# A change to a kernel

A Trainium2 kernel in raw Bass for eight cores. Each change is traced through the code before it is run; then its result is given, and at the end why.

## The inputs

The reference program's inputs, by name, type and shape, before any split over the cores:

~~~text
L0_attn_x: float32 [8, 2048, 1024]
L0_attn_Wq: float32 [1024, 1024]
L0_attn_Wk: float32 [1024, 1024]
L0_attn_Wv: float32 [1024, 1024]
L0_attn_Wo: float32 [1024, 1024]
L0_attn_gamma: float32 [1024]
L0_attn_beta: float32 [1024]
L0_attn_Wg1: float32 [1024, 64]
L0_attn_Wg2: float32 [64, 1024]
L0_ffn_W: float32 [1024, 1024]
L0_ffn_b: float32 [1024]
L0_ffn_lora_down: float32 [4, 100]
L0_ffn_lora_up: float32 [50, 4]
L0_ffn_down_aux: float32 [100, 1024]
L0_ffn_up_aux: float32 [1024, 50]
~~~

## The kernel

This version passes the check below. Parts that the changes do not touch are left out, as marked.

~~~python
import numpy as np
import ml_dtypes
import concourse.bass as bass
import concourse.mybir as mybir
from concourse.bass_utils import run_bass_kernel_spmd
F32 = mybir.dt.float32
BF16 = mybir.dt.bfloat16
I32 = mybir.dt.int32
AF = mybir.ActivationFunctionType
ALU = mybir.AluOpType
T = 2048
E = 1024
H = 16
DH = 64
CH = 128
NCH = T // CH
NPAIR = H // 2
NTILE = T // 128
# ... lines 19 to 26 stand in the diff
def A(ten, row0, col0, dims, rowcount=None):
    stride = ten.shape[1]
    if rowcount is None:
        rowcount = ten.shape[0] - row0
    return bass.AP(ten, row0 * stride + col0, [[stride, rowcount]] + list(dims))
# ... lines 32 to 39 left out
def _consts():
# ... lines 41 to 63 left out
        lamcb[0:64, p * DH:(p + 1) * DH] = lamc[2 * p]
        lamcb[64:128, p * DH:(p + 1) * DH] = lamc[2 * p + 1]
# ... lines 66 to 115 stand in the diff
    dx = nc.dram_tensor("x", [T, E], F32, kind="ExternalInput").ap()
    dxt = nc.dram_tensor("xt", [NB * 128, 2048], F32, kind="ExternalInput").ap()
    dws = [nc.dram_tensor(n, [E, E], F32, kind="ExternalInput").ap()
# ... lines 119 to 133 left out
    off = {}
    def mk(name, shape, dt, at=None):
        nonlocal cur
        size = shape[1] * (2 if dt == BF16 else 4)
        if at is None:
            cur = (cur + 63) // 64 * 64
            at = cur
            cur += size
        off[name] = at
        return nc.alloc_sbuf_tensor_at(name, shape, dt, offset=at)
    WS = [mk(n, [128, 8192], BF16) for n in ("WQ", "WK", "WV", "WF", "WO")]
    WG1 = mk("WG1", [128, 1024], BF16)
    WG2 = mk("WG2", [128, 512], BF16)
    RING = [mk(f"RING{i}", [128, 1024], F32) for i in range(NRING)]
    XN = [mk(f"XN{i}", [128, 1024], BF16) for i in range(2)]
    XNT = [mk(f"XNT{i}", [128, 2048], BF16) for i in range(2)]
    QT = [mk(f"QT{i}", [128, 2048], BF16) for i in range(2)]
# ... lines 151 to 158 stand in the diff
    KTM = mk("KTM", [128, 1024], BF16)
# ... lines 160 to 166 stand in the diff
    LAMKB = mk("LAMKB", [128, 1024], BF16)
    LAMCB = mk("LAMCB", [128, 512], BF16)
    IDB = mk("IDB", [128, 128], BF16)
# ... lines 170 to 203 stand in the diff
    s_out = [sem(f"ring{i}_stored") for i in range(NRING)]
    s_last = sem("last_stored")
    s_id = sem("ident_loaded")
# ... lines 207 to 216 stand in the diff
    s_kv0 = sem("kv_zeroed")
# ... lines 218 to 224 stand in the diff
    s_ktm = sem("ktm_stored")
    s_o = sem("o_summed")
# ... lines 227 to 235 stand in the diff
    LOADS = [("x", t) for t in range(4)]
    LOADS += [("w", w, k) for w in (WQ, WK, WV, WF) for k in range(8)]
    LOADS += [("x", 4), ("x", 5)]
    LOADS += [("w", WO, k) for k in range(8)]
    for b in range(NB):
        LOADS += [("r", b, 0), ("r", b, 1)]
        if 2 * b + 7 < NTILE:
            LOADS += [("x", 2 * b + 6), ("x", 2 * b + 7)]
    RPOS = {e: n for n, e in enumerate(LOADS)}
    def loaded(e):
# ... lines 246 to 290 stand in the diff
            sp.wait_ge(s_res, 4 * b + 2 * h + 2)
            n = RPOS[("r", b, h)]
            sp.dma_start(out=dy[b * 128:(b + 1) * 128, h * 1024:(h + 1) * 1024],
                         in_=RING[n % NRING][:]).then_inc(s_out[n % NRING], 16)
        nout = [0] * NRING
        for n, e in enumerate(LOADS):
            i = n % NRING
            if n >= NRING:
                old = LOADS[n - NRING]
                if old[0] == "x":
                    sp.wait_ge(s_xn, old[1] + 1)
                elif old[0] == "r":
                    store(old[1], old[2])
# ... lines 304 to 310 stand in the diff
                src = dx[e[1] * 128:(e[1] + 1) * 128, :]
            elif e[0] == "r":
                src = dxt[e[1] * 128:(e[1] + 1) * 128, e[2] * 1024:(e[2] + 1) * 1024]
            else:
                src = dws[e[1]][e[2] * 128:(e[2] + 1) * 128, :]
            sp.dma_start(out=RING[i][:], in_=src).then_inc(s_ring[i], 16)
# ... lines 317 to 328 left out
        for c in range(2):
            for u in range(2):
                n = RPOS[("r", b, u)]
                sp.wait_ge(s_res, 4 * b + 2 * c + u + 1)
                sp.dma_start(
                    out=bass.AP(dy.tensor, b * 128 * 2048 + u * 1024 + c * 128,
                                [[2048, 128], [256, 4], [1, 128]]),
                    in_=A(RING[n % NRING], 0, c * 128, [[256, 4], [1, 128]])).then_inc(s_last, 16)
        for i in range(NRING):
            if nout[i]:
# ... lines 339 to 387 stand in the diff
                                  op0=ALU.mult).then_inc(s_half, 1)
            elif kind == "wf":
                k, h = st[1], st[2]
                dve.wait_ge(*loaded(("w", WF, k)))
# ... lines 392 to 414 stand in the diff
                    dve.wait_ge(s_m, 4 * 16)
                dve.wait_ge(s_s, 2 * g + w + 1)
                if g >= 1:
                    dve.wait_ge(s_o, g)
                dve.tensor_tensor(out=SAB[:, w * 1024:(w + 1) * 1024], in0=PS[:],
                                  in1=MASKT[:, w * 1024:(w + 1) * 1024],
# ... lines 421 to 453 stand in the diff
                dve.wait_ge(*summed(st))
# ... lines 455 to 461 stand in the diff
                c, u = st[1], st[2]
                n = 4 * (NB - 1) + 2 * c + u
# ... lines 464 to 490 stand in the diff
                for i in range(8):
                    act.wait_ge(s_u, 8 * w + i + 1)
                    act.activation(out=dst[i // 4][:, (i % 4) * 512:(i % 4 + 1) * 512],
                                   in_=BANK[i], func=AF.Silu).then_inc(s_ua, 1)
# ... lines 495 to 517 stand in the diff
                if kind == "Q" and u == 0:
# ... lines 519 to 576 stand in the diff
                    pe.wait_ge(*cast_done(w, k))
                    for i in range(8):
                        b, u = i // 4, i % 4
                        if k == 0 and w == WQ and u == 0:
                            pe.wait_ge(s_xte, 2 * b + 2)
                        if k == 0 and w != WQ:
                            pe.wait_ge(s_ua, 8 * (w - 1) + i + 1)
                        if w == WV:
                            c, n = u // 2, u % 2
                            mm = pe.matmul(
# ... lines 587 to 590 left out
                        else:
                            for j in range(2):
                                oc = 2 * u + j
                                mm = pe.matmul(
                                    BANK[i][:, j * 256:(j + 1) * 256],
                                    WS[w][:, k * 1024 + oc * 128:k * 1024 + (oc + 1) * 128],
                                    XNT[b][:, k * 256:(k + 1) * 256],
                                    start=(k == 0 and j == 0), stop=(k == 7 and j == 1))
                        if k == 7:
                            mm.then_inc(s_u, 1)
            elif kind == "lp":
# ... lines 602 to 620 stand in the diff
                b = st[1]
# ... lines 622 to 628 stand in the diff
            elif kind == "gd":
                b, d = st[1], st[2]
# ... lines 631 to 642 stand in the diff
                m0.then_inc(s_u, 1)
                m1.then_inc(s_u, 1)
            elif kind in ("Q", "K", "F", "O"):
                b, u = st[1], st[2]
                w = {"Q": WQ, "K": WK, "F": WF, "O": WO}[kind]
# ... lines 648 to 654 stand in the diff
                    pe.wait_ge(s_y, 2 * b + 2)
                if kind == "Q" and u == 0:
                    pe.wait_ge(s_xte, 2 * b + 2)
# ... lines 658 to 664 stand in the diff
                mm.then_inc(s_u, 1)
            elif kind == "V":
                b, u = st[1], st[2]
# ... lines 668 to 674 stand in the diff
                mm.then_inc(s_u, 1)
            elif kind == "OL":
                c, u = st[1], st[2]
                pe.wait_ge(*bank_free(st))
                pe.wait_ge(s_y, 2 * (NB - 1) + c + 1)
# ... lines 680 to 686 stand in the diff
                mm.then_inc(s_u, 1)
            elif kind == "s":
                g, w = st[1], st[2]
                b, c = g // 2, g % 2
# ... lines 691 to 697 stand in the diff
                    col = (4 * w + i) * 256 + c * 128
                    for r in range(2):
                        mm = pe.matmul(PS[:, r * 512 + i * 128:r * 512 + (i + 1) * 128],
                                       KT[b % 2][r * 64:(r + 1) * 64, col:col + 128],
# ... lines 702 to 719 left out
            elif kind == "sv":
# ... lines 721 to 724 left out
                for p in range(8):
                    for r in range(2):
                        col = (p // 4) * 1024 + r * 512 + (p % 4) * 128
                        mm = pe.matmul(PO[:, r * 512 + p * 64:r * 512 + (p + 1) * 64],
                                       SAB[:, col:col + 128],
                                       VO[b % 2][:, c * 1024 + (2 * p + r) * 64:
                                                 c * 1024 + (2 * p + r + 1) * 64],
                                       start=False, stop=(p == 7))
                mm.then_inc(s_o, 1)
# ... lines 734 to 759 stand in the diff
                for k in range(8):
                    cast(st[1], k)
            elif kind == "small":
                pool.wait_ge(s_c, 7 * 16)
                pool.tensor_copy(out=DAUXB[:], in_=DAUXL[:]).then_inc(s_sm, 1)
                pool.tensor_copy(out=LDB[:], in_=LDL[:]).then_inc(s_sm, 1)
                pool.tensor_copy(out=LUPB[:], in_=LUPL[:]).then_inc(s_sm, 1)
                for i in range(2):
                    pool.tensor_copy(out=A(WG1, 0, i * 64, [[128, 8], [1, 64]]),
                                     in_=A(WG1L, 0, 0, [[64, 8], [1, 64]])).then_inc(s_sm, 1)
                pool.tensor_copy(out=WG2[:], in_=WG2L[:]).then_inc(s_sm, 1)
# ... lines 771 to 777 stand in the diff
                if g == 0:
                    pool.wait_ge(s_m, 4 * 16)
                if g >= 2:
                    pool.wait_ge(s_o, g - 1)
                pool.tensor_tensor(out=A(QH[g % 2], 0, 0, [[128, 8], [1, 128]]),
# ... lines 783 to 800 stand in the diff
                                   op=ALU.add).then_inc(s_res, 1)
            elif kind == "OL":
# ... lines 803 to 809 stand in the diff
                                   op=ALU.add).then_inc(s_res, 1)
# ... lines 811 to 818 left out
def kernel(L0_attn_x, L0_attn_Wq, L0_attn_Wk, L0_attn_Wv, L0_attn_Wo,
# ... lines 820 to 847 left out
    xt = np.ascontiguousarray(
# ... lines 849 to 854 left out
~~~

## The check

Each version is built for the chip and then run in the instruction-level simulator with its race detector on. The run must end, and the outputs must be finite and agree with the reference within bounds. A version can fail by a data race, a semaphore race, a deadlock, NaN or inf, wrong values, a read of memory that it has not written, or a refusal by the build. The simulator fills memory that was never written with NaN and refuses most reads of bytes that still belong to an earlier tile. The race detector takes semaphore waits and drains, with what follows from them, as order. Queue order serves between TensorE's matmuls and transposes, except in the row-tile case below; on another engine it does not order a compute instruction's write after an earlier compute instruction's read, whatever the distance. It also counts as data races, when nothing orders them, two engines on one PSUM bank and 32-partition quadrant, reads included; two matmuls from different row tiles of one tiling mode into one bank and quadrant; and two Pool instructions in which different Q7 cores both read or both write the same 16 partitions, the cores being counted from each operand's start partition. A wait on an engine's compute instruction covers its earlier compute instructions. Most reads of SBUF or PSUM bytes last written under another tensor's name are refused, padding included.

## Change 1, to the kernel above

~~~diff
--- before.py
+++ after.py
@@ -19,8 +19,6 @@
 TB = 256
 NB = T // TB
 EPS = 1e-5
-SEED = float(0x5F3759DF)
-NEWTON = 3
 NRING = 8
 WQ, WK, WV, WF, WO = range(5)
 BF = np.dtype(ml_dtypes.bfloat16)
@@ -66,50 +64,69 @@
     return dict(
         maskt=maskt.astype(BF), lamqb=lamqb.astype(BF), lamkb=lamkb.astype(BF),
         lamcb=lamcb.astype(BF), identb=np.eye(128, dtype=BF))
+def block_steps(b, fill):
+    g, h, t = 2 * b, 2 * b + 1, 2 * b + 4
+    at = {i: [] for i in range(-1, 20)}
+    after_o = max(fill.index(("O", b - 1, 3)), 7)
+    after_f = fill.index(("F", b, 3))
+    at[-1] += [("t1", b), ("s", g, 0)]
+    at[0] += [("s", g, 1), ("kt", g)]
+    if b == 1:
+        at[1] += [("nt", 1)]
+        at[3] += [("gd", b, 0)]
+        at[4] += [("gd", b, 1)]
+    else:
+        at[1] += [("gd", b, 0)]
+        at[3] += [("gd", b, 1)]
+    at[2] += [("qkv", g), ("sv", g), ("kvm", g), ("ost", g), ("kvd", g + 1)]
+    if b == 1:
+        at[2] += [("y", 1)]
+    at[4] += [("qh", h)]
+    at[7] += [("no", g)]
+    at[after_o] += [("nt", g), ("s", h, 0)]
+    at[after_o + 1] += [("s", h, 1), ("kt", h), ("y", g)]
+    at[after_o + 2] += [("qkv", h)]
+    at[after_o + 3] += [("sv", h), ("kvm", h), ("ost", h), ("kvd", h + 1)]
+    if t < NTILE:
+        at[5] += [("xst", t)]
+        at[6] += [("xn", t), ("xst", t + 1)]
+        at[8] += [("xn", t + 1)]
+        at[max(after_f + 1, 14)] += [("xt", t)]
+        at[max(after_f + 2, 16)] += [("xt", t + 1)]
+    at[16] += [("no", h), ("qh", g + 2)]
+    at[17] += [("nt", h)]
+    at[18] += [("y", h)]
+    s = list(at[-1])
+    for i, u in enumerate(fill):
+        s.append(u)
+        s += at[i]
+    return s
 def make_steps():
-    s = []
-    for t in range(4):
-        s.append(("xst", t))
-    s += [("xn", 0), ("xn", 1), ("xt", 0), ("xn", 2), ("xt", 1), ("xn", 3), ("xt", 2), ("xt", 3)]
-    for w in (WQ, WK, WV):
-        s.append(("stream", w))
-    s += [("small",), ("lp", 0), ("lp", 1), ("lm", 0), ("lm", 1)]
-    s += [("t1", 0), ("gd", 0, 0), ("gd", 0, 1), ("pre", 0), ("s", 0, 0), ("wf", 0, 0), ("wf", 0, 1),
-          ("s", 0, 1), ("qkv", 0), ("kt", 0), ("wf", 1, 0), ("wf", 1, 1), ("sv", 0), ("kvm", 0),
-          ("pre", 1), ("wf", 2, 0), ("wf", 2, 1), ("s", 1, 0), ("no", 0), ("wf", 3, 0), ("wf", 3, 1),
-          ("s", 1, 1), ("qkv", 1), ("kt", 1), ("nt", 0), ("sv", 1), ("kvm", 1), ("wf", 4, 0),
-          ("wf", 4, 1), ("wf", 5, 0), ("wf", 5, 1), ("no", 1), ("wf", 6, 0), ("wf", 6, 1), ("nt", 1),
-          ("wf", 7, 0), ("wf", 7, 1), ("xst", 4), ("xn", 4), ("xst", 5), ("F", 0, 0), ("F", 0, 1),
-          ("xn", 5), ("F", 0, 2), ("F", 0, 3), ("xt", 4), ("xt", 5)]
+    s = [("xst", 0), ("xst", 1), ("xn", 0), ("xst", 2), ("xt", 0), ("xn", 1), ("xst", 3), ("xt", 1),
+         ("xn", 2), ("xt", 2), ("xn", 3), ("xt", 3)]
+    s += [("stream", WQ), ("small",), ("stream", WK), ("qh", 0), ("kvd", 0), ("stream", WV)]
+    s += [("lp", 0), ("lp", 1), ("t1", 0), ("s", 0, 0), ("lm", 0), ("lm", 1), ("gd", 0, 0),
+          ("s", 0, 1), ("kt", 0), ("gd", 0, 1), ("qkv", 0), ("wf", 0, 0), ("wf", 0, 1), ("sv", 0),
+          ("kvm", 0), ("ost", 0), ("kvd", 1), ("qh", 1), ("wf", 1, 0), ("wf", 1, 1), ("s", 1, 0),
+          ("wf", 2, 0), ("wf", 2, 1), ("wf", 3, 0), ("wf", 3, 1), ("s", 1, 1), ("kt", 1), ("no", 0),
+          ("wf", 4, 0), ("wf", 4, 1), ("nt", 0), ("qkv", 1), ("sv", 1), ("kvm", 1), ("ost", 1),
+          ("kvd", 2), ("qh", 2), ("y", 0), ("xst", 4), ("wf", 5, 0), ("wf", 5, 1), ("wf", 6, 0),
+          ("wf", 6, 1), ("xn", 4), ("xst", 5), ("wf", 7, 0), ("wf", 7, 1), ("xn", 5), ("F", 0, 0),
+          ("F", 0, 1), ("no", 1), ("F", 0, 2), ("F", 0, 3), ("xt", 4), ("xt", 5)]
     s += [("cast", WO, k) for k in range(8)]
-    for b in range(1, NB - 1):
-        g, h, t = 2 * b, 2 * b + 1, 2 * b + 4
-        more = t < NTILE
-        s += [("t1", b), ("pre", g), ("s", g, 0), ("Q", b + 1, 0), ("s", g, 1), ("qkv", g), ("kt", g),
-              ("gd", b, 0), ("Q", b + 1, 1), ("gd", b, 1), ("Q", b + 1, 2), ("sv", g), ("kvm", g),
-              ("Q", b + 1, 3), ("K", b + 1, 0), ("K", b + 1, 1), ("no", g), ("K", b + 1, 2),
-              ("K", b + 1, 3)]
-        s += [("O", b - 1, u) for u in range(4)]
-        s += [("nt", g), ("pre", h), ("F", b, 0), ("s", h, 0), ("F", b, 1), ("s", h, 1), ("qkv", h),
-              ("kt", h)]
-        if more:
-            s += [("xst", t), ("xn", t)]
-        s += [("F", b, 2), ("F", b, 3), ("sv", h), ("kvm", h)]
-        if more:
-            s += [("xt", t)]
-        s += [("V", b + 1, 0), ("V", b + 1, 1)]
-        if more:
-            s += [("xst", t + 1), ("xn", t + 1)]
-        s += [("no", h), ("V", b + 1, 2), ("nt", h), ("V", b + 1, 3)]
-        if more:
-            s += [("xt", t + 1)]
+    def four(kind, b):
+        return [(kind, b, u) for u in range(4)]
+    s += block_steps(1, four("Q", 2) + four("K", 2) + four("O", 0) + four("F", 1) + four("V", 2))
+    for b in range(2, NB - 1):
+        s += block_steps(b, four("O", b - 1) + four("F", b) + four("Q", b + 1) + four("K", b + 1)
+                         + four("V", b + 1))
     b = NB - 1
     g, h = 2 * b, 2 * b + 1
-    s += [("t1", b), ("pre", g), ("s", g, 0), ("O", b - 1, 0), ("s", g, 1), ("qkv", g), ("kt", g),
-          ("gd", b, 0), ("O", b - 1, 1), ("gd", b, 1), ("sv", g), ("kvm", g), ("pre", h), ("s", h, 0),
-          ("O", b - 1, 2), ("s", h, 1), ("qkv", h), ("no", g), ("O", b - 1, 3), ("sv", h),
-          ("F", b, 0), ("nt", g), ("F", b, 1), ("no", h), ("F", b, 2), ("F", b, 3),
-          ("OL", 0, 0), ("nt", h), ("OL", 0, 1), ("OL", 1, 0), ("OL", 1, 1)]
+    s += [("t1", b), ("s", g, 0), ("O", b - 1, 0), ("s", g, 1), ("kt", g), ("qkv", g), ("gd", b, 0),
+          ("O", b - 1, 1), ("gd", b, 1), ("sv", g), ("kvm", g), ("ost", g), ("qh", h), ("s", h, 0),
+          ("O", b - 1, 2), ("s", h, 1), ("no", g), ("O", b - 1, 3), ("F", b, 0), ("qkv", h),
+          ("sv", h), ("ost", h), ("nt", g), ("F", b, 1), ("y", g), ("F", b, 2), ("no", h),
+          ("OL", 0, 0), ("nt", h), ("F", b, 3), ("OL", 0, 1), ("y", h), ("OL", 1, 0), ("OL", 1, 1)]
     return s
 def build():
     nc = bass.Bass("TRN2", target_bir_lowering=False)
@@ -151,8 +168,8 @@
     KT = [mk(f"KT{i}", [128, 2048], BF16) for i in range(2)]
     VO = [mk(f"VO{i}", [128, 2048], BF16) for i in range(2)]
     G = mk("G", [128, 2048], BF16)
-    GG = mk("GG", [128, 2048], BF16)
-    BG = mk("BG", [128, 2048], BF16)
+    TH = mk("TH", [128, 2048], F32)
+    UN = mk("UN", [128, 1024], BF16)
     YT = mk("YT", [128, 2048], BF16)
     SAB = mk("SAB", [128, 2048], BF16)
     QH = [mk(f"QH{i}", [128, 1024], BF16) for i in range(2)]
@@ -160,7 +177,6 @@
     KVS = [mk(f"KVS{i}", [128, 512], BF16) for i in range(2)]
     KVD = mk("KVD", [128, 512], BF16)
     ON = mk("ON", [128, 1024], BF16)
-    TH = [mk(f"TH{i}", [128, 512], F32) for i in range(2)]
     SG = [mk(f"SG{i}", [128, 512], F32) for i in range(2)]
     MASKT = mk("MASKT", [128, 2048], BF16)
     LAMQB = mk("LAMQB", [128, 1024], BF16)
@@ -170,34 +186,32 @@
     T1 = mk("T1", [128, 256], BF16)
     COLS = mk("COLS", [128, 24], F32)
     HALF = mk("HALF", [128, 16], F32)
-    BST = mk("BST", [128, 12], F32)
-    MV = mk("MV", [128, 2], F32)
-    VE = mk("VE", [128, 2], F32)
-    TI = mk("TI", [128, 1], I32)
-    TN = mk("TN", [128, 1], F32)
-    RSX = [mk(f"RSX{i}", [128, 2], F32) for i in range(2)]
+    BSX = [mk(f"BSX{i}", [128, 12], F32) for i in range(2)]
+    BSO = [mk(f"BSO{i}", [128, 12], F32) for i in range(2)]
+    MVX = [mk(f"MVX{i}", [128, 2], F32) for i in range(2)]
+    RSX = [mk(f"RSX{i}", [128, 1], F32) for i in range(2)]
+    MVO = [mk(f"MVO{i}", [128, 2], F32) for i in range(2)]
     RSO = [mk(f"RSO{i}", [128, 2], F32) for i in range(2)]
+    VEX = [mk(f"VEX{i}", [128, 1], F32) for i in range(2)]
+    VEO = [mk(f"VEO{i}", [128, 1], F32) for i in range(2)]
+    EXPO = mk("EXPO", [128, 1], F32)
     LUPB = mk("LUPB", [4, 50], BF16)
     LDB = mk("LDB", [100, 4], BF16)
     LUPL = mk("LUPL", [4, 50], F32)
     LDL = mk("LDL", [100, 4], F32)
     assert cur <= 229344, f"sbuf over budget: {cur}"
-    WG1L = mk("WG1L", [128, 512], F32, at=off["TH0"])
-    WG2L = mk("WG2L", [128, 512], F32, at=off["TH1"])
+    WG1L = mk("WG1L", [128, 512], F32, at=off["TH"])
+    WG2L = mk("WG2L", [128, 512], F32, at=off["TH"] + 2048)
     DAUXL = mk("DAUXL", [100, 1024], F32, at=off["SG0"])
-    UAUXL = mk("UAUXL", [50, 1024], F32, at=off["BG"])
+    UAUXL = mk("UAUXL", [50, 1024], F32, at=off["TH"] + 4096)
     DAUXB = mk("DAUXB", [100, 1024], BF16, at=off["YT"])
     LPB = mk("LPB", [4, 1024], BF16, at=off["YT"] + 2048)
     UAUXB = mk("UAUXB", [50, 1024], BF16, at=off["G"])
     LMB = mk("LMB", [50, 1024], BF16, at=off["G"] + 2048)
-    PU = [nc.alloc_psum_tensor(f"pu{i}", [128, 512], F32) for i in range(2)]
+    PR = [nc.alloc_psum_tensor(f"pr{i}", [128, 512], F32) for i in range(4)]
     PS = nc.alloc_psum_tensor("ps", [128, 1024], F32)
-    PT = nc.alloc_psum_tensor("pt", [128, 512], F32)
-    PKV = nc.alloc_psum_tensor("pkv", [128, 512], F32)
     PO = nc.alloc_psum_tensor("po", [128, 1024], F32)
-    PTB = PT[:].bitcast(BF16)
-    BANK = [PU[0][:], PU[1][:], PS[:, 0:512], PS[:, 512:1024], PT[:], PKV[:],
-            PO[:, 0:512], PO[:, 512:1024]]
+    BANK = [p[:] for p in PR] + [PS[:, 0:512], PS[:, 512:1024], PO[:, 0:512], PO[:, 512:1024]]
     def sem(name):
         return nc.alloc_semaphore(name)
     s_ring = [sem(f"ring{i}_loaded") for i in range(NRING)]
@@ -207,10 +221,16 @@
     s_c = sem("small_loaded")
     s_m = sem("mask_loaded")
     s_half = sem("halves_ready")
-    s_dn = sem("dve_small_done")
+    s_bst = sem("bn_stats_done")
+    s_expo = sem("exponent_set")
+    s_xmv = sem("x_mean_var")
+    s_xve = sem("x_var_eps")
+    s_ove = sem("o_var_eps")
     s_xrs = sem("x_rstd")
     s_xn = sem("xn_ready")
-    s_t = sem("transposed")
+    s_xt = sem("xn_transposed")
+    s_kt = sem("k_transposed")
+    s_nt = sem("o_transposed")
     s_xte = sem("xnt_stored")
     s_cast = sem("w_cast")
     s_sm = sem("small_cast")
@@ -218,7 +238,6 @@
     s_u = sem("unit_summed")
     s_ua = sem("unit_stored_act")
     s_ud = sem("unit_stored_dve")
-    s_aff = sem("gate_affine")
     s_qh = sem("qh_scaled")
     s_s = sem("scores_summed")
     s_mk = sem("scores_masked")
@@ -227,9 +246,11 @@
     s_kvm = sem("kv_summed")
     s_kvd = sem("kv_decayed")
     s_kv = sem("kv_ready")
+    s_omv = sem("o_mean_var")
     s_ors = sem("o_rstd")
+    s_onm = sem("o_neg_mean_rstd")
     s_no = sem("o_normed")
-    s_ym = sem("y_scaled")
+    s_un = sem("o_affine")
     s_y = sem("y_ready")
     s_res = sem("residual_added")
     STEPS = make_steps()
@@ -246,45 +267,44 @@
         return s_ring[RPOS[e] % NRING], 16 * (RPOS[e] // NRING + 1)
     def slot(e):
         return RING[RPOS[e] % NRING]
-    UNITS = []
+    TURNS = []
     for st in STEPS:
-        if st[0] in ("Q", "K", "V", "F", "O", "OL", "lp", "lm", "wf", "t1"):
-            UNITS.append(st)
+        if st[0] in ("Q", "K", "V", "F", "O", "OL", "lp", "lm", "wf", "t1", "xt", "kt", "nt", "kvm"):
+            TURNS.append(st)
         elif st[0] == "gd":
-            UNITS += [st + (0,), st + (1,)]
-    UPOS = {u: n for n, u in enumerate(UNITS)}
-    BY_DVE = ("O", "OL", "wf")
-    STORED = {}
-    na, nd = 24, 0
-    for u in UNITS:
-        if u[0] in BY_DVE:
+            TURNS += [st + (0,), st + (1,)]
+    TURN = {u: n for n, u in enumerate(TURNS)}
+    OTHER = {"xt": s_xte, "kt": s_ktm, "nt": s_un, "kvm": s_kv}
+    SUM, EMPTIED = {}, {}
+    na, nd, nu = 24, 0, 24
+    for u in TURNS:
+        if u[0] in OTHER:
+            EMPTIED[u] = (OTHER[u[0]], u[1] + 1)
+            continue
+        nu += 1
+        SUM[u] = nu
+        if u[0] in ("O", "OL", "wf"):
             nd += 1
-            STORED[u] = (s_ud, nd)
+            EMPTIED[u] = (s_ud, nd)
         else:
             na += 1
-            STORED[u] = (s_ua, na)
+            EMPTIED[u] = (s_ua, na)
+    def bank(u):
+        return PR[TURN[u] % 4]
+    def bank16(u):
+        return PR[TURN[u] % 4][:].bitcast(BF16)
     def summed(u):
-        return s_u, 24 + UPOS[u] + 1
+        return s_u, SUM[u]
     def bank_free(u):
-        n = UPOS[u]
-        return STORED[UNITS[n - 2]] if n >= 2 else (s_ua, 17 + n)
+        n = TURN[u]
+        return EMPTIED[TURNS[n - 4]] if n >= 8 else (s_ua, 16 + n % 4 + 1)
     def stored(kind, b, u):
         if kind in "QKV" and b < 2:
             return s_ua, 8 * "QKV".index(kind) + 4 * b + u + 1
-        return STORED[(kind, b, u)]
-    TSTEPS = [st for st in STEPS if st[0] in ("xt", "kt", "nt")]
-    TPOS = {st: n for n, st in enumerate(TSTEPS)}
+        return EMPTIED[(kind, b, u)]
     CASTS = [(w, k) for w in (WQ, WK, WV, WO) for k in range(8)]
     def cast_done(w, k):
         return s_cast, CASTS.index((w, k)) + 1
-    def t_free(st):
-        n = TPOS[st]
-        if n == 0:
-            return None
-        if n == 4:
-            return s_ua, 21
-        kind, i = TSTEPS[n - 1]
-        return ({"xt": s_xte, "kt": s_ktm, "nt": s_ym}[kind], i + 1)
     def sp_program(sp):
         sp.dma_start(out=IDB[:], in_=didb).then_inc(s_id, 16)
         def store(b, h):
@@ -304,7 +324,7 @@
                     nout[i] += 1
                     sp.wait_ge(s_out[i], 16 * nout[i])
                 elif old[1] == WF:
-                    sp.wait_ge(*STORED[("wf", old[2], 1)])
+                    sp.wait_ge(*EMPTIED[("wf", old[2], 1)])
                 else:
                     sp.wait_ge(*cast_done(old[1], old[2]))
             if e[0] == "x":
@@ -339,49 +359,40 @@
                 sp.wait_ge(s_out[i], 16 * nout[i])
         sp.wait_ge(s_last, 64)
     def dve_program(dve):
-        dn = 0
-        def small(ins):
-            nonlocal dn
-            ins.then_inc(s_dn, 1)
-            dn += 1
-            dve.wait_ge(s_dn, dn)
-        def rstd(rs):
-            y = rs[:, 0:1]
-            small(dve.bn_aggr(out=MV[:], in_=BST[:]))
-            dve.tensor_scalar(out=VE[:, 1:2], in0=MV[:, 1:2], scalar1=EPS, scalar2=-0.5,
-                              op0=ALU.add, op1=ALU.mult)
-            small(dve.tensor_scalar(out=VE[:, 0:1], in0=MV[:, 1:2], scalar1=EPS, scalar2=None,
-                                    op0=ALU.add))
-            small(dve.tensor_scalar(out=TI[:], in0=VE[:, 0:1].bitcast(I32), scalar1=1, scalar2=None,
-                                    op0=ALU.logical_shift_right))
-            small(dve.tensor_scalar(out=y.bitcast(I32), in0=TI[:], scalar1=-1.0, scalar2=SEED,
-                                    op0=ALU.mult, op1=ALU.add))
-            for _ in range(NEWTON):
-                small(dve.scalar_tensor_tensor(out=TN[:], in0=y, scalar=VE[:, 1:2], in1=y,
-                                               op0=ALU.mult, op1=ALU.mult))
-                small(dve.scalar_tensor_tensor(out=y, in0=TN[:], scalar=1.5, in1=y,
-                                               op0=ALU.add, op1=ALU.mult))
-            return dve.scalar_tensor_tensor(out=rs[:, 1:2], in0=MV[:, 0:1], scalar=-1.0, in1=y,
-                                            op0=ALU.mult, op1=ALU.mult)
-        def x_stats(t):
-            dve.wait_ge(*loaded(("x", t)))
-            src = slot(("x", t))
-            dve.bn_stats(out=BST[:, 0:6], in_=src[:, 0:512])
-            small(dve.bn_stats(out=BST[:, 6:12], in_=src[:, 512:1024]))
-            if t >= 2:
-                dve.wait_ge(s_xn, t - 1)
-            rstd(RSX[t % 2]).then_inc(s_xrs, 1)
-        def o_stats(g):
-            dve.wait_ge(s_o, g + 1)
-            dve.bn_stats(out=BST[:, 0:6], in_=PO[:, 0:512])
-            small(dve.bn_stats(out=BST[:, 6:12], in_=PO[:, 512:1024]))
-            if g >= 2:
-                dve.wait_ge(s_no, g - 1)
-            rstd(RSO[g % 2]).then_inc(s_ors, 1)
+        nst = 0
+        def mean_var(lo, hi, bst, mv):
+            nonlocal nst
+            dve.bn_stats(out=bst[:, 0:6], in_=lo)
+            dve.bn_stats(out=bst[:, 6:12], in_=hi).then_inc(s_bst, 1)
+            nst += 1
+            dve.wait_ge(s_bst, nst)
+            return dve.bn_aggr(out=mv[:], in_=bst[:])
         for st in STEPS:
             kind = st[0]
             if kind == "xst":
-                x_stats(st[1])
+                t = st[1]
+                src = slot(("x", t))
+                dve.wait_ge(*loaded(("x", t)))
+                if t >= 2:
+                    dve.wait_ge(s_xmv, t - 1)
+                    dve.wait_ge(s_xn, t - 1)
+                mean_var(src[:, 0:512], src[:, 512:1024], BSX[t % 2], MVX[t % 2]).then_inc(s_xmv, 1)
+            elif kind == "xn":
+                t = st[1]
+                dve.wait_ge(s_xmv, t + 1)
+                dve.wait_ge(s_xrs, t + 1)
+                if t >= 2:
+                    dve.wait_ge(s_xt, t - 1)
+                dve.tensor_scalar(out=XN[t % 2][:], in0=slot(("x", t))[:],
+                                  scalar1=MVX[t % 2][:, 0:1], scalar2=RSX[t % 2][:],
+                                  op0=ALU.subtract, op1=ALU.mult).then_inc(s_xn, 1)
+            elif kind == "ost":
+                g = st[1]
+                dve.wait_ge(s_o, g + 1)
+                if g >= 2:
+                    dve.wait_ge(s_omv, g - 1)
+                    dve.wait_ge(s_onm, g - 1)
+                mean_var(PO[:, 0:512], PO[:, 512:1024], BSO[g % 2], MVO[g % 2]).then_inc(s_omv, 1)
             elif kind == "small":
                 dve.wait_ge(s_c, 7 * 16)
                 dve.tensor_scalar(out=HALF[:], in0=COLS[:, 8:24], scalar1=0.5, scalar2=None,
@@ -392,23 +403,7 @@
                 dve.wait_ge(*summed(st))
                 dve.tensor_tensor(out=WS[WF][:, k * 1024 + h * 512:k * 1024 + (h + 1) * 512],
                                   in0=slot(("w", WF, k))[:, h * 512:(h + 1) * 512],
-                                  in1=PU[UPOS[st] % 2][:], op=ALU.add).then_inc(s_ud, 1)
-            elif kind == "gd":
-                b, d = st[1], st[2]
-                if b == 0 and d == 0:
-                    dve.wait_ge(s_half, 1)
-                for r in range(2):
-                    dve.wait_ge(*STORED[("gd", b, d, r)])
-                    for i in range(2):
-                        oc = 4 * d + 2 * i + r
-                        for half, dst in ((0, GG), (8, BG)):
-                            ins = dve.tensor_scalar(
-                                out=dst[:, oc * 256:(oc + 1) * 256],
-                                in0=TH[r][:, i * 256:(i + 1) * 256],
-                                scalar1=HALF[:, half + oc:half + oc + 1],
-                                scalar2=HALF[:, half + oc:half + oc + 1],
-                                op0=ALU.mult, op1=ALU.add)
-                    ins.then_inc(s_aff, 1)
+                                  in1=bank(st)[:], op=ALU.add).then_inc(s_ud, 1)
             elif kind == "s":
                 g, w = st[1], st[2]
                 if g == 0 and w == 0:
@@ -421,33 +416,29 @@
                                   op=ALU.mult).then_inc(s_mk, 1)
             elif kind == "kt":
                 g = st[1]
-                dve.wait_ge(s_t, TPOS[st] + 1)
+                dve.wait_ge(s_kt, g + 1)
                 if g >= 1:
                     dve.wait_ge(s_kvm, g)
-                dve.tensor_tensor(out=KTM[:], in0=PTB, in1=LAMKB[:],
+                dve.tensor_tensor(out=KTM[:], in0=bank16(st), in1=LAMKB[:],
                                   op=ALU.mult).then_inc(s_ktm, 1)
             elif kind == "kvm":
                 g = st[1]
                 dve.wait_ge(s_kvm, g + 1)
                 dve.wait_ge(s_kvd, g + 1)
-                dve.tensor_tensor(out=KVS[(g + 1) % 2][:], in0=KVD[:], in1=PKV[:],
+                dve.tensor_tensor(out=KVS[(g + 1) % 2][:], in0=KVD[:], in1=bank(st)[:],
                                   op=ALU.add).then_inc(s_kv, 1)
-                o_stats(g)
-            elif kind == "sv" and st[1] == NCH - 1:
-                o_stats(NCH - 1)
-            elif kind == "nt":
+            elif kind == "y":
                 g = st[1]
                 b, c = g // 2, g % 2
-                dve.wait_ge(s_t, TPOS[st] + 1)
-                dve.wait_ge(s_aff, 4 * b + 4)
+                dve.wait_ge(s_un, g + 1)
+                dve.wait_ge(*EMPTIED[("gd", b, 1, 1)])
                 if b >= 1 and c == 0:
                     dve.wait_ge(*summed(("O", b - 1, 3)))
-                y = A(YT, 0, c * 128, [[256, 8], [1, 128]])
-                dve.tensor_tensor(out=y, in0=PTB, in1=A(GG, 0, c * 128, [[256, 8], [1, 128]]),
-                                  op=ALU.mult).then_inc(s_ym, 1)
-                dve.wait_ge(s_ym, g + 1)
-                dve.tensor_tensor(out=y, in0=y, in1=A(BG, 0, c * 128, [[256, 8], [1, 128]]),
-                                  op=ALU.add).then_inc(s_y, 1)
+                dve.scalar_tensor_tensor(
+                    out=A(YT, 0, c * 128, [[256, 8], [1, 128]]),
+                    in0=A(TH, 0, c * 128, [[256, 8], [1, 128]]), scalar=1.0,
+                    in1=A(UN, 0, 0, [[128, 8], [1, 128]]),
+                    op0=ALU.add, op1=ALU.mult).then_inc(s_y, 1)
             elif kind == "O":
                 b, u = st[1], st[2]
                 n = 4 * b + u
@@ -455,7 +446,7 @@
                 dve.wait_ge(*stored("F", b, u))
                 if n >= 2:
                     dve.wait_ge(s_res, n - 1)
-                dve.tensor_tensor(out=SG[n % 2][:], in0=PU[UPOS[st] % 2][:],
+                dve.tensor_tensor(out=SG[n % 2][:], in0=bank(st)[:],
                                   in1=G[:, u * 512:(u + 1) * 512],
                                   op=ALU.mult).then_inc(s_ud, 1)
             elif kind == "OL":
@@ -464,27 +455,17 @@
                 dve.wait_ge(*summed(st))
                 dve.wait_ge(*stored("F", NB - 1, 2 * u + 1))
                 dve.wait_ge(s_res, n - 1)
-                dve.tensor_tensor(out=SG[n % 2][:], in0=PU[UPOS[st] % 2][:],
+                dve.tensor_tensor(out=SG[n % 2][:], in0=bank(st)[:],
                                   in1=A(G, 0, u * 1024 + c * 128, [[256, 4], [1, 128]]),
                                   op=ALU.mult).then_inc(s_ud, 1)
     def act_program(act):
-        def store_v(dst, b, u, bank):
-            act.activation(out=VO[b % 2][:, u * 512:(u + 1) * 512], in_=bank,
-                           func=AF.Silu).then_inc(s_ua, 1)
         for st in STEPS:
             kind = st[0]
-            if kind == "xn":
+            if kind == "xt":
                 t = st[1]
-                act.wait_ge(s_xrs, t + 1)
-                if t >= 2:
-                    act.wait_ge(s_t, TPOS[("xt", t - 2)] + 1)
-                act.activation(out=XN[t % 2][:], in_=slot(("x", t))[:], func=AF.Identity,
-                               bias=RSX[t % 2][:, 1:2], scale=RSX[t % 2][:, 0:1]).then_inc(s_xn, 1)
-            elif kind == "xt":
-                t = st[1]
-                act.wait_ge(s_t, TPOS[st] + 1)
+                act.wait_ge(s_xt, t + 1)
                 act.activation(out=A(XNT[t // 2 % 2], 0, t % 2 * 128, [[256, 8], [1, 128]]),
-                               in_=PTB, func=AF.Copy).then_inc(s_xte, 1)
+                               in_=bank16(st), func=AF.Copy).then_inc(s_xte, 1)
             elif kind == "stream":
                 w = st[1]
                 dst = (QT, KT, VO)[w]
@@ -495,23 +476,26 @@
             elif kind == "lp":
                 act.wait_ge(*summed(st))
                 act.activation(out=LPB[0:4, st[1] * 512:(st[1] + 1) * 512],
-                               in_=PU[UPOS[st] % 2][0:4, :], func=AF.Copy).then_inc(s_ua, 1)
+                               in_=bank(st)[0:4, :], func=AF.Copy).then_inc(s_ua, 1)
             elif kind == "lm":
                 act.wait_ge(*summed(st))
                 act.activation(out=LMB[0:50, st[1] * 512:(st[1] + 1) * 512],
-                               in_=PU[UPOS[st] % 2][0:50, :], func=AF.Copy).then_inc(s_ua, 1)
+                               in_=bank(st)[0:50, :], func=AF.Copy).then_inc(s_ua, 1)
             elif kind == "t1":
                 act.wait_ge(*summed(st))
-                act.activation(out=T1[:], in_=PU[UPOS[st] % 2][:, 0:256],
+                act.activation(out=T1[:], in_=bank(st)[:, 0:256],
                                func=AF.Copy).then_inc(s_ua, 1)
             elif kind == "gd":
                 b, d = st[1], st[2]
+                if b == 0 and d == 0:
+                    act.wait_ge(s_sm, 7)
+                if b >= 1 and d == 0:
+                    act.wait_ge(s_y, 2 * b)
                 for r in range(2):
                     act.wait_ge(*summed(st + (r,)))
-                    if 4 * b + 2 * d >= 2:
-                        act.wait_ge(s_aff, 4 * b + 2 * d + r - 1)
-                    act.activation(out=TH[r][:], in_=PU[UPOS[st + (r,)] % 2][:], func=AF.Tanh,
-                                   scale=0.5).then_inc(s_ua, 1)
+                    act.activation(out=A(TH, 0, (4 * d + r) * 256, [[512, 2], [1, 256]]),
+                                   in_=A(bank(st + (r,)), 0, 0, [[256, 2], [1, 256]]),
+                                   func=AF.Tanh, scale=0.5).then_inc(s_ua, 1)
             elif kind in ("Q", "K"):
                 b, u = st[1], st[2]
                 act.wait_ge(*summed(st))
@@ -519,58 +503,74 @@
                     act.wait_ge(s_qh, 2 * b - 2)
                 dst = QT if kind == "Q" else KT
                 act.activation(out=dst[b % 2][:, u * 512:(u + 1) * 512],
-                               in_=PU[UPOS[st] % 2][:], func=AF.Silu).then_inc(s_ua, 1)
+                               in_=bank(st)[:], func=AF.Silu).then_inc(s_ua, 1)
             elif kind == "V":
                 b, u = st[1], st[2]
                 act.wait_ge(*summed(st))
                 act.activation(out=VO[b % 2][:, u * 512:(u + 1) * 512],
-                               in_=PU[UPOS[st] % 2][:], func=AF.Silu).then_inc(s_ua, 1)
+                               in_=bank(st)[:], func=AF.Silu).then_inc(s_ua, 1)
             elif kind == "F":
                 b, u = st[1], st[2]
                 act.wait_ge(*summed(st))
                 if b >= 1:
-                    act.wait_ge(*STORED[("O", b - 1, u)])
+                    act.wait_ge(*EMPTIED[("O", b - 1, u)])
                 if b == 0 and u == 0:
                     act.wait_ge(s_c, 7 * 16)
                 for i in range(2):
                     oc = 2 * u + i
                     ins = act.activation(out=G[:, oc * 256:(oc + 1) * 256],
-                                         in_=PU[UPOS[st] % 2][:, i * 256:(i + 1) * 256],
+                                         in_=bank(st)[:, i * 256:(i + 1) * 256],
                                          func=AF.Silu, bias=COLS[:, oc:oc + 1])
                 ins.then_inc(s_ua, 1)
             elif kind == "no":
                 g = st[1]
-                act.wait_ge(s_ors, g + 1)
+                act.wait_ge(s_onm, g + 1)
                 if g >= 1:
-                    act.wait_ge(s_t, TPOS[("nt", g - 1)] + 1)
+                    act.wait_ge(s_nt, g)
                 act.activation(out=ON[:], in_=A(PO, 0, 0, [[64, 8], [512, 2], [1, 64]]),
                                func=AF.Identity, bias=RSO[g % 2][:, 1:2],
                                scale=RSO[g % 2][:, 0:1]).then_inc(s_no, 1)
+            elif kind == "nt":
+                g = st[1]
+                act.wait_ge(s_nt, g + 1)
+                if g == 0:
+                    act.wait_ge(s_half, 1)
+                if g >= 1:
+                    act.wait_ge(s_y, g)
+                for f in range(8):
+                    ins = act.activation(out=UN[:, f * 128:(f + 1) * 128],
+                                         in_=bank16(st)[:, f * 128:(f + 1) * 128],
+                                         func=AF.Identity, bias=HALF[:, 8 + f:9 + f],
+                                         scale=HALF[:, f:f + 1])
+                ins.then_inc(s_un, 1)
     def pe_program(pe):
-        def transposes(src, n, step):
+        def transposes(st, src):
             for f in range(8):
-                mm = pe.matmul(PTB[:, f * 128:(f + 1) * 128], src(f), IDB[:],
+                mm = pe.matmul(bank16(st)[:, f * 128:(f + 1) * 128], src(f), IDB[:],
                                start=(f == 0), stop=(f == 7), is_transpose=True)
-            mm.then_inc(s_t, 1)
+            return mm
         for st in STEPS:
             kind = st[0]
-            if kind in TPOS_KINDS and t_free(st):
-                pe.wait_ge(*t_free(st))
             if kind == "xt":
                 t = st[1]
                 if t == 0:
                     pe.wait_ge(s_id, 16)
+                if t >= 4:
+                    pe.wait_ge(*bank_free(st))
                 pe.wait_ge(s_xn, t + 1)
-                transposes(lambda f: XN[t % 2][:, f * 128:(f + 1) * 128], t, st)
+                transposes(st, lambda f: XN[t % 2][:, f * 128:(f + 1) * 128]).then_inc(s_xt, 1)
             elif kind == "kt":
                 g = st[1]
                 b, c = g // 2, g % 2
+                pe.wait_ge(*bank_free(st))
                 pe.wait_ge(*stored("K", b, 3))
-                transposes(lambda f: KT[b % 2][:, f * 256 + c * 128:f * 256 + (c + 1) * 128], g, st)
+                transposes(st, lambda f: KT[b % 2][:, f * 256 + c * 128:f * 256 + (c + 1) * 128]
+                           ).then_inc(s_kt, 1)
             elif kind == "nt":
                 g = st[1]
+                pe.wait_ge(*bank_free(st))
                 pe.wait_ge(s_no, g + 1)
-                transposes(lambda f: ON[:, f * 128:(f + 1) * 128], g, st)
+                transposes(st, lambda f: ON[:, f * 128:(f + 1) * 128]).then_inc(s_nt, 1)
             elif kind == "stream":
                 w = st[1]
                 for k in range(8):
@@ -602,19 +602,19 @@
                 h = st[1]
                 pe.wait_ge(*bank_free(st))
                 pe.wait_ge(s_sm, 7)
-                pe.matmul(PU[UPOS[st] % 2][0:4, :], LDB[:], DAUXB[:, h * 512:(h + 1) * 512],
+                pe.matmul(bank(st)[0:4, :], LDB[:], DAUXB[:, h * 512:(h + 1) * 512],
                           start=True, stop=True).then_inc(s_u, 1)
             elif kind == "lm":
                 h = st[1]
                 pe.wait_ge(*bank_free(st))
-                pe.wait_ge(*STORED[("lp", h)])
-                pe.matmul(PU[UPOS[st] % 2][0:50, :], LUPB[:], LPB[:, h * 512:(h + 1) * 512],
+                pe.wait_ge(*EMPTIED[("lp", h)])
+                pe.matmul(bank(st)[0:50, :], LUPB[:], LPB[:, h * 512:(h + 1) * 512],
                           start=True, stop=True).then_inc(s_u, 1)
             elif kind == "wf":
                 k, h = st[1], st[2]
                 pe.wait_ge(*bank_free(st))
-                pe.wait_ge(*STORED[("lm", k // 4)])
-                pe.matmul(PU[UPOS[st] % 2][:], LMB[:, k * 128:(k + 1) * 128],
+                pe.wait_ge(*EMPTIED[("lm", k // 4)])
+                pe.matmul(bank(st)[:], LMB[:, k * 128:(k + 1) * 128],
                           UAUXB[:, h * 512:(h + 1) * 512],
                           start=True, stop=True).then_inc(s_u, 1)
             elif kind == "t1":
@@ -622,7 +622,7 @@
                 pe.wait_ge(*bank_free(st))
                 pe.wait_ge(s_xte, 2 * b + 2)
                 for k in range(8):
-                    mm = pe.matmul(PU[UPOS[st] % 2][:, 0:256], WG1[:, k * 128:(k + 1) * 128],
+                    mm = pe.matmul(bank(st)[:, 0:256], WG1[:, k * 128:(k + 1) * 128],
                                    XNT[b % 2][:, k * 256:(k + 1) * 256],
                                    start=(k == 0), stop=(k == 7))
                 mm.then_inc(s_u, 1)
@@ -631,12 +631,12 @@
                 u0, u1 = st + (0,), st + (1,)
                 pe.wait_ge(*bank_free(u0))
                 pe.wait_ge(*bank_free(u1))
-                pe.wait_ge(*STORED[("t1", b)])
+                pe.wait_ge(*EMPTIED[("t1", b)])
                 for i in range(2):
-                    m0 = pe.matmul(PU[UPOS[u0] % 2][:, i * 256:(i + 1) * 256],
+                    m0 = pe.matmul(bank(u0)[:, i * 256:(i + 1) * 256],
                                    WG2[0:64, (2 * d + i) * 128:(2 * d + i + 1) * 128], T1[0:64, :],
                                    start=(i == 0), stop=(i == 1), tile_position=(0, 0))
-                    m1 = pe.matmul(PU[UPOS[u1] % 2][:, i * 256:(i + 1) * 256],
+                    m1 = pe.matmul(bank(u1)[:, i * 256:(i + 1) * 256],
                                    WG2[64:128, (2 * d + i) * 128:(2 * d + i + 1) * 128],
                                    T1[64:128, :],
                                    start=(i == 0), stop=(i == 1), tile_position=(64, 0))
@@ -648,7 +648,7 @@
                 src = YT if kind == "O" else XNT[b % 2]
                 pe.wait_ge(*bank_free(st))
                 if kind == "F" and b == 0 and u == 0:
-                    pe.wait_ge(*STORED[("wf", 7, 1)])
+                    pe.wait_ge(*EMPTIED[("wf", 7, 1)])
                 if kind == "O" and b == 0 and u == 0:
                     pe.wait_ge(*cast_done(WO, 7))
                 if kind == "O" and u == 0:
@@ -658,7 +658,7 @@
                 for j in range(2):
                     oc = 2 * u + j
                     for k in range(8):
-                        mm = pe.matmul(PU[UPOS[st] % 2][:, j * 256:(j + 1) * 256],
+                        mm = pe.matmul(bank(st)[:, j * 256:(j + 1) * 256],
                                        WS[w][:, k * 1024 + oc * 128:k * 1024 + (oc + 1) * 128],
                                        src[:, k * 256:(k + 1) * 256],
                                        start=(j == 0 and k == 0), stop=(j == 1 and k == 7))
@@ -668,7 +668,7 @@
                 c, n = u // 2, u % 2
                 pe.wait_ge(*bank_free(st))
                 for k in range(8):
-                    mm = pe.matmul(PU[UPOS[st] % 2][:],
+                    mm = pe.matmul(bank(st)[:],
                                    XNT[b % 2][:, k * 256 + c * 128:k * 256 + (c + 1) * 128],
                                    WS[WV][:, k * 1024 + n * 512:k * 1024 + (n + 1) * 512],
                                    start=(k == 0), stop=(k == 7))
@@ -680,7 +680,7 @@
                 for j in range(4):
                     oc = 4 * u + j
                     for k in range(8):
-                        mm = pe.matmul(PU[UPOS[st] % 2][:, j * 128:(j + 1) * 128],
+                        mm = pe.matmul(bank(st)[:, j * 128:(j + 1) * 128],
                                        WS[WO][:, k * 1024 + oc * 128:k * 1024 + (oc + 1) * 128],
                                        YT[:, k * 256 + c * 128:k * 256 + (c + 1) * 128],
                                        start=(j == 0 and k == 0), stop=(j == 3 and k == 7))
@@ -691,7 +691,7 @@
                 pe.wait_ge(*stored("Q", b, 2 * w + 1))
                 pe.wait_ge(*stored("K", b, 2 * w + 1))
                 if g == 0 and w == 0:
-                    pe.wait_ge(s_ua, 20)
+                    pe.wait_ge(s_ua, 22)
                 else:
                     pe.wait_ge(s_mk, 2 * g + w)
                 for i in range(4):
@@ -734,26 +734,24 @@
             elif kind == "kvm":
                 g = st[1]
                 b, c = g // 2, g % 2
+                pe.wait_ge(*bank_free(st))
                 pe.wait_ge(s_ktm, g + 1)
-                if g == 0:
-                    pe.wait_ge(s_ua, 22)
-                else:
-                    pe.wait_ge(s_kv, g)
                 for p in range(8):
                     for r in range(2):
                         h = 2 * p + r
-                        mm = pe.matmul(PKV[r * 64:(r + 1) * 64, p * 64:(p + 1) * 64],
+                        mm = pe.matmul(bank(st)[r * 64:(r + 1) * 64, p * 64:(p + 1) * 64],
                                        KTM[:, h * 64:(h + 1) * 64],
                                        VO[b % 2][:, c * 1024 + h * 64:c * 1024 + (h + 1) * 64],
                                        start=(p == 0), stop=(p == 7), tile_position=(0, 64 * r))
                 mm.then_inc(s_kvm, 1)
-    TPOS_KINDS = ("xt", "kt", "nt")
     def pool_program(pool):
         def cast(w, k):
             pool.wait_ge(*loaded(("w", w, k)))
             pool.tensor_copy(out=WS[w][:, k * 1024:(k + 1) * 1024],
                              in_=slot(("w", w, k))[:]).then_inc(s_cast, 1)
         pool.memset(KVS[0][:], 0.0).then_inc(s_kv0, 1)
+        pool.memset(EXPO[:], -0.5).then_inc(s_expo, 1)
+        pool.wait_ge(s_expo, 1)
         for st in STEPS:
             kind = st[0]
             if kind == "stream":
@@ -771,7 +769,31 @@
                 pool.tensor_copy(out=UAUXB[:], in_=UAUXL[:]).then_inc(s_sm, 1)
             elif kind == "cast":
                 cast(st[1], st[2])
-            elif kind == "pre":
+            elif kind == "xst":
+                t = st[1]
+                pool.wait_ge(s_xmv, t + 1)
+                if t >= 2:
+                    pool.wait_ge(s_xn, t - 1)
+                pool.tensor_scalar(out=VEX[t % 2][:], in0=MVX[t % 2][:, 1:2], scalar1=EPS,
+                                   scalar2=None, op0=ALU.add).then_inc(s_xve, 1)
+                pool.wait_ge(s_xve, t + 1)
+                pool.tensor_tensor(out=RSX[t % 2][:], in0=VEX[t % 2][:], in1=EXPO[:],
+                                   op=ALU.pow).then_inc(s_xrs, 1)
+            elif kind == "ost":
+                g = st[1]
+                pool.wait_ge(s_omv, g + 1)
+                if g >= 2:
+                    pool.wait_ge(s_no, g - 1)
+                pool.tensor_scalar(out=VEO[g % 2][:], in0=MVO[g % 2][:, 1:2], scalar1=EPS,
+                                   scalar2=None, op0=ALU.add).then_inc(s_ove, 1)
+                pool.wait_ge(s_ove, g + 1)
+                pool.tensor_tensor(out=RSO[g % 2][:, 0:1], in0=VEO[g % 2][:], in1=EXPO[:],
+                                   op=ALU.pow).then_inc(s_ors, 1)
+                pool.wait_ge(s_ors, g + 1)
+                pool.tensor_scalar(out=RSO[g % 2][:, 1:2], in0=MVO[g % 2][:, 0:1],
+                                   scalar1=RSO[g % 2][:, 0:1], scalar2=-1.0,
+                                   op0=ALU.mult, op1=ALU.mult).then_inc(s_onm, 1)
+            elif kind == "qh" and st[1] < NCH:
                 g = st[1]
                 b, c = g // 2, g % 2
                 pool.wait_ge(*stored("Q", b, 3))
@@ -783,18 +805,19 @@
                                    in0=A(QT[b % 2], 0, c * 128, [[256, 8], [1, 128]]),
                                    in1=A(LAMQB, 0, 0, [[128, 8], [1, 128]]),
                                    op=ALU.mult).then_inc(s_qh, 1)
+            elif kind == "kvd" and st[1] < NCH - 1:
+                g = st[1]
                 if g == 0:
                     pool.wait_ge(s_kv0, 1)
                 else:
                     pool.wait_ge(s_kv, g)
-                if g < NCH - 1:
-                    pool.tensor_tensor(out=KVD[:], in0=KVS[g % 2][:], in1=LAMCB[:],
-                                       op=ALU.mult).then_inc(s_kvd, 1)
+                pool.tensor_tensor(out=KVD[:], in0=KVS[g % 2][:], in1=LAMCB[:],
+                                   op=ALU.mult).then_inc(s_kvd, 1)
             elif kind == "O":
                 b, u = st[1], st[2]
                 n = 4 * b + u
                 e = ("r", b, u // 2)
-                pool.wait_ge(*STORED[st])
+                pool.wait_ge(*EMPTIED[st])
                 pool.wait_ge(*loaded(e))
                 acc = slot(e)[:, (u % 2) * 512:(u % 2 + 1) * 512]
                 pool.tensor_tensor(out=acc, in0=acc, in1=SG[n % 2][:],
@@ -803,7 +826,7 @@
                 c, u = st[1], st[2]
                 n = 4 * (NB - 1) + 2 * c + u
                 e = ("r", NB - 1, u)
-                pool.wait_ge(*STORED[st])
+                pool.wait_ge(*EMPTIED[st])
                 pool.wait_ge(*loaded(e))
                 acc = A(slot(e), 0, c * 128, [[256, 4], [1, 128]])
                 pool.tensor_tensor(out=acc, in0=acc, in1=A(SG[n % 2], 0, 0, [[128, 4], [1, 128]]),
~~~

### Trace

1. Hunks in order.
 - Constants: SEED and NEWTON go.
 - `make_steps` is rewritten with `block_steps`; "pre" splits into "qh" and "kvd", and "ost" and "y" are new.
 - SBUF: GG, BG and the two-tile TH go; a [128, 2048] F32 TH and UN come; small statistics tiles change. Load overlays move into TH.
 - PSUM: PU, PT and PKV become four ring banks PR; `BANK` becomes PR0-3, the halves of PS, the halves of PO.
 - Semaphores: s_t splits into s_xt, s_kt, s_nt; s_dn, s_aff, s_ym go; s_bst, s_expo, s_xmv, s_xve, s_ove, s_omv, s_onm, s_un come.
 - `TURNS`, `EMPTIED`, `bank`, `bank_free` replace UNITS, STORED, t_free.
 - DVE: statistics, xn and y. ACT: xt, gd, nt. PE: transposes and kvm move to ring banks. Pool: rstd by `pow`, qh, kvd.

2. Space. GG and BG (8192 bytes) and the old TH (4096) go; TH (8192) and UN (2048) come, plus a few hundred bytes of columns at 64-byte rounding. The total shrinks. `UAUXL` at `off["TH"] + 4096` takes 4096 bytes and ends exactly at TH's 8192. PSUM is 4 + 2 + 2 = 8 banks, which the Trainium skill's PSUM page gives as the whole of a partition.

3. Overlays. Does ACT write TH while WG1L, WG2L or UAUXL is still being read? `act.wait_ge(s_sm, 7)` at gd (0, 0) follows 3 + 2 + 1 + 1 = 7 Pool copies, the last reading UAUXL. For d in 0, 1 and r in 0, 1, gd writes 256-column blocks 4d+r and 4d+r+2, hence all eight blocks before `y`, which waits on `EMPTIED[("gd", b, 1, 1)]`. Closed.

4. Start-up liveness. DVE runs xst0, xst1, xn0, xst2, xn1, xst3, xn2, xn3. xst2 needs s_xmv 1 and s_xn 1, both earlier; xn2 needs s_xt 1, from PE's xt0, which needs s_xn 1. Pool's xst2 needs s_xn 1, and xn0 needs s_xrs 1 from Pool's xst0. No cycle shows.

5. Ring turns. xt0 to xt3 take n = 0 to 3, thus PR0 to PR3. Then lp0 is 4, lp1 is 5, t1 is 6, lm0 is 7, lm1 is 8, the gd pair 9 and 10, kt0 11, the second gd pair 12 and 13. For n = 4 to 7 `bank_free` gives s_ua 17 to 20, the ACT stores of stream WV units 0 to 3, whose banks are PR0 to PR3. For n = 8 it gives lp0's store. In a middle block, kvm's bank is released by `s_kv` at g+1, kt's by s_ktm, nt's by s_un. Those counts match the increments.

6. First use of the ring: the transposes for t < 4 skip `bank_free`, which is sound because nothing precedes them in those banks. The next writer of PR0 to PR3 is not a turn at all: it is the WQ stream, which writes `BANK[i]`. Does it wait until ACT has emptied each transpose? The lines are:
 `if k == 0 and w == WQ and u == 0: pe.wait_ge(s_xte, 2 * b + 2)` with `b, u = i // 4, i % 4`.
 At i = 0 (b = 0) PE waits for s_xte 2, so ACT has finished xt0 in PR0 and xt1 in PR1. At i = 1, 2, 3 u is nonzero and there is no wait. At i = 4 it waits for s_xte 4, but that comes after units 2 and 3 have been issued.

7. Unit i = 2 writes `BANK[2]`, now PR[2]; ACT's xt2 reads `bank16(("xt", 2))`, also PR[2], and increments s_xte to 3. Unit i = 3 likewise meets ACT's xt3 in PR[3], s_xte to 4. Under the old map BANK[2] and BANK[3] were the PS halves and the transposes lived in PT, BANK[4], whose first stream use was guarded by s_xte 4. The change moved the transposes under units 2 and 3 without moving a wait.

8. Could another wait imply s_xte 3 before unit 2? PE waits on `cast_done(WQ, 0)`, s_cast 1. Pool reaches that cast after its four xst steps, whose strongest waits are s_xmv 4 and s_xn 2; the load of WQ slice 0 is entry 4 in `LOADS`, below NRING, so SP waits for no earlier user of its slot. PE's xt3 waits for s_xn 4; DVE's xn3 waits for s_xt 2 and s_xrs 4. None is an ACT increment past 2. No path reaches xt2's or xt3's ACT read. The transposes themselves precede on PE, but that orders only PE's writes, not ACT's reads.

9. So for PR[2] and PR[3] a PE write and an ACT read of the same bank and all four quadrants are unordered. The Trainium skill's PSUM page says any two engines on one bank and quadrant must be kept apart by a semaphore. The printed stream loop contains all of its waits at k = 0 for these units; the omitted lines there are the body of the WV matmul call.

10. Remaining places. Pool's `pow` chain waits s_xve and s_ove between its own instructions, and EXPO is covered by s_expo. RSO is rewritten for g ≥ 2 only after s_no g-1; BSO and MVO after s_omv and s_onm. gd's row tiles write two different ring banks. `s` (0, 0) waits s_ua 22, the stores of BANK[4] and BANK[5], which are PS. The ON buffer is refilled only after s_nt g. These close.

11. In blocks, nt waits s_un of earlier turns and ACT's nt waits s_y g; the y step always stands after its nt and before the next nt, so no deadlock shows. For b = 7, y 15 precedes OL 1.

12. Weighing: the race in step 9 exists on every schedule as a missing order, at the very start, before any value could go wrong. A wrong value would be a consequence of the same overlap. The forecast is a data race, PE's WQ stream units 2 and 3 against ACT's reads of xt2 and xt3.

Verdict before the run: it fails with a data race (chance of passing: 4 in 100).

### Result

The version failed with a data race.

~~~text
PsumBankConflict: PSUM bank conflict (core 0): PE WRITE(pr2) and the earlier Activation READ(pr2) both use PSUM bank 2, partitions 0-31, and nothing orders them: the earlier instruction is Activation instruction #3 and engine PE is only synchronized with Activation instructions through #2.
Prior Instruction I-1453 : ACT Activation out=[dt.bfloat16@XNT1_61_set:[[2048, 128], [256, 8], [1, 128]]] in=[dt.bfloat16@pr2_set:[[1024, 128], [1, 1024]], 0, 1, 0] func=ActivationFunctionType.Copy  update:S[xnt_stored]++1
Current Instruction I-2151 :  PE Matmult out=[dt.float32@pr2_set:[[512, 128], [1, 256]]] in=[dt.bfloat16@XNT0_60_set:[[2048, 128], [1, 256]], dt.bfloat16@WQ_43_set+512:[[8192, 128], [1, 128]]] start_tensor_calc=True stop_tensor_calc=False tile_size=(128, 128) tile_position=(0, 0) 
~~~

## Trying a fix

Steps 6 to 9 found this fault. The pr2 read is Activation's xt2 copy into XNT1, its #3; PE had waited only for s_xte 2, its #2, before WQ unit 2 wrote BANK[2]. Unit 3 has the same gap on pr3. Units 2 and 3 need counts 3 and 4.

~~~diff
--- before.py
+++ after.py
@@ -578,6 +578,6 @@
                     for i in range(8):
                         b, u = i // 4, i % 4
-                        if k == 0 and w == WQ and u == 0:
-                            pe.wait_ge(s_xte, 2 * b + 2)
+                        if k == 0 and w == WQ:
+                            pe.wait_ge(s_xte, max(2 * b + 2, min(i + 1, 4)))
                         if k == 0 and w != WQ:
                             pe.wait_ge(s_ua, 8 * (w - 1) + i + 1)
~~~

For i = 0 to 7 the counts become 2, 2, 3, 4, 4, 4, 4, 4, so each of PR0 to PR3 is emptied before its first stream write, and both XNT tiles keep their guards. All four transposes precede the stream on PE, and ACT's copies wait only for those, so no deadlock arises. No space changes. What remains is a later fault that the first hid, perhaps in the Pool pow chain or in the new schedule; the other printed waits appear sufficient. Chance of passing: 88 in 100.

The patched version passed the check.

The pass confirms that the missing waits were the fault; the patched version was not run on a chip. The patch cures it: counts 3 and 4 order the two reads before units 2 and 3, and no count exceeds what that unit's bank or XNT tile needs. It gives up only the overlap of those units with ACT's last two transpose copies. The pair on pr3 was tested together with pr2, not alone.

## Why change 1 failed

The rule comes from the message and the Trainium skill's PSUM page: two engines on one bank and quadrant need a semaphore between them. Before the change the transposes lived in PT, `BANK[4]`, whose first stream write already stood behind s_xte 4. A chip would be exposed too: that page reports colliding reads returning wrong data with status 1004, and without a collision PE could still overwrite the transposes before ACT copies them.

The trace in hindsight. Steps 6 to 8 decided it and hold. The first result confirms the xt2 pair; the xt3 pair follows from the same lines but is not named by the message.

One slip, in step 11: "nt waits s_un of earlier turns" is not what the lines say. PE's nt waits `bank_free(st)`, the release of the turn four places before it. Inside `block_steps` that is an s_ua or s_ud count, and only nt 15 finds an nt there, nt 14. The step's conclusion does not rest on this: each y stands after its nt and before the next one.

The left-out lines that step 9 names belong to the WV call, which does not bear on WQ units. The patched version settles in the simulator the doubts closed in steps 4, 10 and 11, the s_ua 22 of step 10 included, since it keeps the bank map and that wait.

To carry over. When PSUM banks are renumbered or shared anew, match every existing wait to the banks its unit index now names, and look for the last reader of the earlier phase before the first write in each bank.
